# Block-softmax denominators: a floor carried in the value tile's sum columns, and a transposed layout for the per-block outputs

A Trainium2 kernel in raw Bass, reviewed for correctness before it was run.

## The reference

~~~python
import numpy as np
import jax
import jax.numpy as jnp
def _softmax(x, axis=-1):
    return jax.nn.softmax(x, axis=axis)
def _gelu(x):
    return jax.nn.gelu(x, approximate=True)
def _silu(x):
    return jax.nn.silu(x)
def _sigmoid(x):
    return jax.nn.sigmoid(x)
def _layernorm(x, axis=-1, eps=1e-05):
    m = jnp.mean(x, axis=axis, keepdims=True)
    v = jnp.var(x, axis=axis, keepdims=True)
    return (x - m) / jnp.sqrt(v + eps)
def _scatter_add(tgt, idx, src, axis=0):
    return tgt.at[idx].add(src)
def _segment_sum(src, seg, n):
    return jax.ops.segment_sum(src, seg, n)
kernel_name = 'mk_seq_preln_d1_jaxref_r8_23317b'
def setup_inputs(seed: int=0):
    np.random.seed(seed)
    _w = jnp.asarray
    def _L0_attn_setup():
        import jax, jax.numpy as jnp
        import numpy as np
        B_ = 2
        S_ = 256
        H_ = 256
        NH = 16
        HD = H_ // NH
        BS = 32
        SCALE = 1.0 / np.sqrt(HD).astype(np.float32)
        def _split_heads(x):
            b, s, _ = x.shape
            return x.reshape(b, s, NH, HD).transpose(0, 2, 1, 3)
        def _attn(q, k, v):
            b, h, s, d = q.shape
            nb = s // BS
            kb = k.reshape(b, h, nb, BS, d)
            vb = v.reshape(b, h, nb, BS, d)
            scores = jnp.einsum('bhsd,bhjkd->bhsjk', q, kb) * SCALE
            qi = jnp.arange(s)
            bi = qi // BS
            bj = jnp.arange(nb)
            kidx = bj[:, None] * BS + jnp.arange(BS)[None, :]
            diag_mask = (bi[:, None, None] == bj[None, :, None]) & (kidx[None] > qi[:, None, None])
            scores = jnp.where(diag_mask[None, None], -jnp.inf, scores)
            w = jax.nn.softmax(scores.astype(jnp.float32), axis=-1)
            include = (bj[None, :] <= bi[:, None]).astype(w.dtype)
            w = w * include[None, None, :, :, None]
            out = jnp.einsum('bhsjk,bhjkd->bhsd', w, vb)
            norm = jnp.sum(w, axis=(-2, -1), keepdims=False)[..., None]
            return out / (norm + 1e-06)
        key = jax.random.key(seed)
        ks = jax.random.split(key, 5)
        return {'hidden_states': jax.random.normal(ks[0], (B_, S_, H_), dtype=jnp.float32), 'Wq': jax.random.normal(ks[1], (H_, H_), dtype=jnp.float32) * 0.02, 'Wk': jax.random.normal(ks[2], (H_, H_), dtype=jnp.float32) * 0.02, 'Wv': jax.random.normal(ks[3], (H_, H_), dtype=jnp.float32) * 0.02, 'Wo': jax.random.normal(ks[4], (H_, H_), dtype=jnp.float32) * 0.02}
    _L0_attn_in = _L0_attn_setup()
    def _L0_ffn_setup():
        import jax, jax.numpy as jnp
        import numpy as np
        NUM_EXPERTS = 8
        TOP_K = 2
        MODEL_DIM = 256
        INTER_DIM = 128
        GATE_SCALE = 1.0
        UP_SCALE = 0.0
        key = jax.random.key(seed)
        k1, k2, k3, k4 = jax.random.split(key, 4)
        hidden_states = jax.random.normal(k1, (2, 256, MODEL_DIM), jnp.float32)
        router_gate = jax.random.normal(k2, (NUM_EXPERTS, MODEL_DIM), jnp.float32) * 0.02
        expert_gate_up = jax.random.normal(k3, (NUM_EXPERTS, MODEL_DIM, 2 * INTER_DIM), jnp.float32) * 0.02
        expert_down = jax.random.normal(k4, (NUM_EXPERTS, INTER_DIM, MODEL_DIM), jnp.float32) * 0.02
        return {'hidden_states': hidden_states, 'router_gate': router_gate, 'expert_gate_up': expert_gate_up, 'expert_down': expert_down}
    _L0_ffn_in = _L0_ffn_setup()
    _d = {'L0_attn_hidden_states': _L0_attn_in['hidden_states'], 'L0_attn_Wq': _L0_attn_in['Wq'], 'L0_attn_Wk': _L0_attn_in['Wk'], 'L0_attn_Wv': _L0_attn_in['Wv'], 'L0_attn_Wo': _L0_attn_in['Wo'], 'L0_ffn_router_gate': _L0_ffn_in['router_gate'], 'L0_ffn_expert_gate_up': _L0_ffn_in['expert_gate_up'], 'L0_ffn_expert_down': _L0_ffn_in['expert_down']}
    _x0 = _d['L0_attn_hidden_states']
    _d['L0_attn_hidden_states'] = jax.random.normal(jax.random.fold_in(jax.random.key(seed), 1), (8, 256, 256), dtype=_x0.dtype)
    del _x0
    return _d
def reference(L0_attn_hidden_states, L0_attn_Wq, L0_attn_Wk, L0_attn_Wv, L0_attn_Wo, L0_ffn_router_gate, L0_ffn_expert_gate_up, L0_ffn_expert_down):
    def _L0_attn_ref(hidden_states, Wq, Wk, Wv, Wo):
        import jax, jax.numpy as jnp
        import numpy as np
        B_ = 2
        S_ = 256
        H_ = 256
        NH = 16
        HD = H_ // NH
        BS = 32
        SCALE = 1.0 / np.sqrt(HD).astype(np.float32)
        def _split_heads(x):
            b, s, _ = x.shape
            return x.reshape(b, s, NH, HD).transpose(0, 2, 1, 3)
        def _attn(q, k, v):
            b, h, s, d = q.shape
            nb = s // BS
            kb = k.reshape(b, h, nb, BS, d)
            vb = v.reshape(b, h, nb, BS, d)
            scores = jnp.einsum('bhsd,bhjkd->bhsjk', q, kb) * SCALE
            qi = jnp.arange(s)
            bi = qi // BS
            bj = jnp.arange(nb)
            kidx = bj[:, None] * BS + jnp.arange(BS)[None, :]
            diag_mask = (bi[:, None, None] == bj[None, :, None]) & (kidx[None] > qi[:, None, None])
            scores = jnp.where(diag_mask[None, None], -jnp.inf, scores)
            w = jax.nn.softmax(scores.astype(jnp.float32), axis=-1)
            include = (bj[None, :] <= bi[:, None]).astype(w.dtype)
            w = w * include[None, None, :, :, None]
            out = jnp.einsum('bhsjk,bhjkd->bhsd', w, vb)
            norm = jnp.sum(w, axis=(-2, -1), keepdims=False)[..., None]
            return out / (norm + 1e-06)
        q = _split_heads(hidden_states @ Wq.T)
        k = _split_heads(hidden_states @ Wk.T)
        v = _split_heads(hidden_states @ Wv.T)
        o = _attn(q, k, v)
        b, h, s, d = o.shape
        merged = o.transpose(0, 2, 1, 3).reshape(b, s, h * d)
        return merged @ Wo.T
    def _L0_ffn_ref(hidden_states, router_gate, expert_gate_up, expert_down):
        import jax, jax.numpy as jnp
        import numpy as np
        NUM_EXPERTS = 8
        TOP_K = 2
        MODEL_DIM = 256
        INTER_DIM = 128
        GATE_SCALE = 1.0
        UP_SCALE = 0.0
        orig_shape = hidden_states.shape
        hs = hidden_states.reshape(-1, orig_shape[-1])
        T = hs.shape[0]
        logits = hs @ router_gate.T
        probs = jax.nn.softmax(logits.astype(jnp.float32), axis=-1)
        topk_scores, topk_idx = jax.lax.top_k(probs, TOP_K)
        topk_scores = topk_scores / jnp.sum(topk_scores, axis=-1, keepdims=True)
        scores_f = topk_scores.T.reshape(-1).astype(hs.dtype)
        ids_f = topk_idx.T.reshape(-1)
        order = jnp.argsort(ids_f)
        sorted_ids = ids_f[order]
        scores_sorted = scores_f[order]
        token_slots = order % T
        x = hs[token_slots]
        inter = jnp.zeros((x.shape[0], 2 * INTER_DIM), x.dtype)
        for e in range(NUM_EXPERTS):
            m = (sorted_ids == e)[:, None]
            inter = inter + jnp.where(m, x, 0) @ expert_gate_up[e]
        gate = inter[..., 0::2]
        up = inter[..., 1::2]
        h = (up + UP_SCALE) * jax.nn.silu(gate * GATE_SCALE)
        out_rows = jnp.zeros((x.shape[0], MODEL_DIM), x.dtype)
        for e in range(NUM_EXPERTS):
            m = (sorted_ids == e)[:, None]
            out_rows = out_rows + jnp.where(m, h, 0) @ expert_down[e]
        out = jnp.zeros_like(hs).at[token_slots].add(out_rows * scores_sorted[:, None])
        return out.reshape(orig_shape)
    x = L0_attn_hidden_states
    x = x + _L0_attn_ref(_layernorm(x, axis=-1), L0_attn_Wq, L0_attn_Wk, L0_attn_Wv, L0_attn_Wo)
    x = x + _L0_ffn_ref(_layernorm(x, axis=-1), L0_ffn_router_gate, L0_ffn_expert_gate_up, L0_ffn_expert_down)
    return x
_drawn_inputs = setup_inputs
def setup_inputs(seed=0):
    import zlib
    import numpy as np
    out = dict(_drawn_inputs(seed))
    spreads = {}
    factors = {'L0_attn_Wq': 8.0,
     'L0_attn_Wk': 8.0,
     'L0_attn_Wv': 3.244,
     'L0_attn_Wo': 3.295,
     'L0_ffn_router_gate': 7.638,
     'L0_ffn_expert_gate_up': 6.636,
     'L0_ffn_expert_down': 6.643}
    for name, (base, spread) in spreads.items():
        noise = np.random.default_rng([zlib.crc32(name.encode()), seed]).standard_normal(out[name].shape)
        drawn = base * np.exp(spread * noise) if base else spread * noise
        out[name] = jnp.asarray(drawn.astype(out[name].dtype))
    for name, factor in factors.items():
        out[name] = (out[name] * factor).astype(out[name].dtype)
    return out
~~~

## The kernel before

This version passed the check below.

Parts that the change does not touch are left out, as marked.

~~~python
from contextlib import ExitStack
import concourse.bass as bass
from concourse import mybir
ALU = mybir.AluOpType
ACT = mybir.ActivationFunctionType
AX = mybir.AxisListType
F32 = mybir.dt.float32
F32R = mybir.dt.float32r
BF16 = mybir.dt.bfloat16
P = 128
NB = 8
S = 256
TT = S // P
H = 256
KT = H // P
NH = 16
HD = H // NH
BS = 32
NBLK = S // BS
BPT = P // BS
NE = 8
NI = 128
EPS = 1e-5
SCALE = 0.25
MASKED = -1.0e30
Q_PART = [0, 1, 2, 0, 1, 0]
K_PART = [0, 0, 0, 1, 1, 2]
NPART = 3
DOT_ROWS = len(Q_PART) * HD
MAX_ROWS = NBLK * NPART
STACK = DOT_ROWS + MAX_ROWS
NC_ = BPT + NBLK
SC = NC_ * BS
VW = HD + 1
PW = BPT * VW
CONSTS = 224
TRIPS = 2
SP_ORDER = (
    "xload1 w0.0-1 xres0 xload2 qP0 kP0 w0.2 stack0 xload3 qP1 w0.3 kP1 w0.4 stack1 mS0 w0.5 qP2 kP2 "
    "w0.6-8 mS1 stack2 w0.9-10 qP3 w0.11 kP3 w0.12 xres1 stack3",
    "xload4 mS2 qP4 kP4 dx0.0-1 xres2 stack4",
    "mS6 dx4.0 xres6 dx4.1 mS7 dx5.0 xres7 dx5.1 dx6.0-1 dx7.0-1",
)
ACT_ORDER = (
# ... lines 45 to 56 left out
POOL_ORDER = (
# ... lines 58 to 65 left out
DVE_ORDER = (
# ... lines 67 to 76 left out
PE_ORDER = (
# ... lines 78 to 91 left out
SHARED = ("oT", "dn", "wo", "xT", "q", "k", "x2T", "rt", "lt", "sT", "sb", "gu", "mT", "v")
PER = {"A": 8, "B": 8, "PV": 8, "dn": 2, "gu": 8, "sb": 4}
class Seq:
# ... lines 95 to 105 left out
    def minus(self, n):
        return Seq(self.trip, self.base - n)
def wait(eng, sem, value):
    if isinstance(value, int) and value <= 0:
        return
# ... lines 111 to 142 left out
BANK, BEFORE = shared_banks()
def preln_block_attention_moe(nc, x, wqkv, wo, wr, wgu, wdn, consts, tables, blocks, selc, out, parts_d, max_d):
    with ExitStack() as ctx:
        def sb(name, shape, dt):
            return ctx.enter_context(nc.sbuf_tensor(name, shape, dt))
        def pb(name):
            return ctx.enter_context(nc.psum_tensor(name, [P, 512], F32))
        def sem(name):
            return ctx.enter_context(nc.semaphore(name))
        wqkv_h, wqkv_l = (sb(f"wqkv_{n}", [P, KT, 3 * H], F32R) for n in "hl")
        wo_h, wo_l = (sb(f"wo_{n}", [P, KT, H], F32R) for n in "hl")
        wgu_h, wgu_l = (sb(f"wgu_{n}", [P, NE, KT, 2, NI], F32R) for n in "hl")
        wdn_h, wdn_l = (sb(f"wdn_{n}", [P, NE, H], F32R) for n in "hl")
        wr_sb = sb("wr_sb", [P, KT, NE], F32)
        wr_parts = sb("wr_parts", [P, KT, 2, NE], F32R)
        raw = [sb(f"raw{n}", [P, 3 * H], F32) for n in range(2)]
        cst = sb("cst", [P, CONSTS], F32)
        ident_f = cst[:, 0:P]
        excluded = cst[:, P:P + NC_]
        norm = cst[:, P + NC_:P + NC_ + TT]
        before = cst[:, 152:216].rearrange("p (a b) -> p a b", a=NE)
        add_parts = cst[0:2 * NE, 216:CONSTS]
        tables_b = sb("tables_b", [P, 3, P], BF16)
        ident_b, mask_a, mask_b = (tables_b[:, n, :] for n in range(3))
        sel = sb("sel", [MAX_ROWS, NE, P], BF16)
        minus_half = sb("minus_half", [P, TT], F32)
        x_sb = sb("x_sb", [P, TT, H], F32)
        stats = [sb(f"stats{n}", [P, TT, 6], F32) for n in range(2)]
        mv = [sb(f"mv{n}", [P, TT, 2], F32) for n in range(2)]
        veps = [sb(f"veps{n}", [P, TT], F32) for n in range(2)]
        rstd = [sb(f"rstd{n}", [P, TT], F32) for n in range(2)]
        xn = sb("xn", [P, TT, H], F32)
        xt_h, xt_l = (sb(f"xt_{n}", [P, KT, S], F32R) for n in "hl")
        parts = sb("parts", [P, 2, KT, NPART, S], BF16)
        rest = [sb(f"rest{n}", [P, KT, S], F32) for n in range(2)]
        QS = [sb(f"QS{n}", [STACK, NH, S], BF16) for n in range(2)]
        KS = [sb(f"KS{n}", [STACK, NH, S], BF16) for n in range(2)]
        VB = [sb(f"VB{n}", [P, TT, NH, PW], F32) for n in range(2)]
        nmax = sb("nmax", [P, 16, NH], F32)
        mpart = sb("mpart", [P, NPART, 16 * NH], BF16)
        mrest = sb("mrest", [P, 16 * NH], F32)
        mt_sb = sb("mt_sb", [P, NPART, S], BF16)
        PT = [sb(f"PT{n}", [P, 2, SC], F32) for n in range(2)]
        lsum = sb("lsum", [P, 2, NC_], F32)
        linv = sb("linv", [P, 2, NC_], F32)
        oblk = sb("oblk", [P, 2, NC_, HD], F32)
        o_sb = sb("o_sb", [P, TT, H], F32)
        ot_h, ot_l = (sb(f"ot_{n}", [P, KT, S], F32R) for n in "hl")
        xres = sb("xres", [P, TT, H], F32)
        x1 = [sb(f"x1{n}", [P, TT, H], F32) for n in range(2)]
        xn2 = sb("xn2", [P, TT, H], F32)
        x2_h, x2_l = (sb(f"x2_{n}", [P, KT, S], F32R) for n in "hl")
        lparts = sb("lparts", [2 * NE, S], F32)
        logit = sb("logit", [P, TT, NE], F32)
        lmax = sb("lmax", [P, TT], F32)
        ldiff = sb("ldiff", [P, TT, NE], F32)
        lexp = sb("lexp", [P, TT, NE], F32)
        above = sb("above", [P, TT, NE, NE], F32)
        equal = sb("equal", [P, TT, NE, NE], F32)
        beats = sb("beats", [P, TT, NE, NE], F32)
        rank = sb("rank", [P, TT, NE], F32)
# ... lines 204 to 216 left out
        SA = [pb(f"SA{n}") for n in range(2)]
        SB = [pb(f"SB{n}") for n in range(2)]
        PO = [pb(f"PO{n}") for n in range(2)]
        X = [pb(f"X{n}") for n in range(2)]
# ... lines 221 to 227 left out
        waits_met = sem("waits_met")
        v_cleared = sem("v_cleared")
        x_loaded, xres_loaded = sem("x_loaded"), sem("xres_loaded")
        stats_done = [sem(f"stats_done{n}") for n in range(2)]
        mv_done = [sem(f"mv_done{n}") for n in range(2)]
        veps_done = [sem(f"veps_done{n}") for n in range(2)]
        rstd_done = [sem(f"rstd_done{n}") for n in range(2)]
        xn_done, xn2_done, x1_done = sem("xn_done"), sem("xn2_done"), sem("x1_done")
        hi_copied = {s: sem(f"{s}_hi") for s in ("xT", "oT", "x2T", "q", "k")}
        rest_done, mid_done, low_done = sem("rest_done"), sem("mid_done"), sem("low_done")
        parts_stored = sem("parts_stored")
        stack_loaded = [sem(f"stack_loaded{n}") for n in range(2)]
        a_ready, a_max = sem("a_ready"), sem("a_max")
        m_high, m_rest, m_mid, m_low = sem("m_high"), sem("m_rest"), sem("m_mid"), sem("m_low")
        m_stored, m_loaded = sem("m_stored"), sem("m_loaded")
        b_ready, exp_done = sem("b_ready"), sem("exp_done")
        pv_ready, pv_drained = sem("pv_ready"), sem("pv_drained")
        sum_done, inv_done, o_done = sem("sum_done"), sem("inv_done"), sem("o_done")
        lmax_done, ldiff_done, lexp_done = sem("lmax_done"), sem("ldiff_done"), sem("lexp_done")
        cmp_done, tied_done, beats_done, rank_done = sem("cmp_done"), sem("tied_done"), sem("beats_done"), sem("rank_done")
        picked_done, psumm_done, pinv_done, score_done = sem("picked_done"), sem("psumm_done"), sem("pinv_done"), sem("score_done")
        s_high, s_rest, s_mid, s_low = sem("s_high"), sem("s_rest"), sem("s_mid"), sem("s_low")
        tanh_done, act_done, hid_done, hid_hi, hid_lo = sem("tanh_done"), sem("act_done"), sem("hid_done"), sem("hid_hi"), sem("hid_lo")
        out_stored = [sem(f"out_stored{n}") for n in range(2)]
        chunks = []
        for kt in range(KT):
            chunks.append((wqkv[:, kt, :], 3 * H, wqkv_h[:, kt, :], wqkv_l[:, kt, :]))
        N_QKV = len(chunks)
        chunks.append((wo.rearrange("p k n -> p (k n)"), KT * H,
                       wo_h[:, :, :].rearrange("p k n -> p (k n)"), wo_l[:, :, :].rearrange("p k n -> p (k n)")))
        N_WO = len(chunks)
        for e in range(NE):
            v = [w[:, e:e + 1].rearrange("p e k g n -> p (e k g n)") for w in (wgu, wgu_h[:, :, :, :, :], wgu_l[:, :, :, :, :])]
            chunks.append((v[0], KT * 2 * NI, v[1], v[2]))
        N_GU = len(chunks)
# ... lines 263 to 265 left out
        N_DN = len(chunks)
# ... lines 267 to 276 left out
        def _(sp):
# ... lines 278 to 282 left out
            sp.sem_inc(out_stored[1], 1)
            sp.dma_start(cst[:, :], consts).then_inc(consts_loaded, 16)
            load_chunk(0)
            load_chunk(1)
            sp.dma_start(tables_b[:, :, :], tables.bitcast(BF16).rearrange("p (a n) -> p a n", a=3)).then_inc(tables_loaded, 16)
            sp.dma_start(wr_sb[:, :, :], wr).then_inc(wr_loaded, 16)
            for n in range(2):
                ind = blocks.bitcast(BF16).unsqueeze(1).to_broadcast([MAX_ROWS, NH, S])
                sp.dma_start(KS[n][DOT_ROWS:STACK, :, :], ind).then_inc(blocks_loaded, 16)
            sp.dma_start(sel[:, :, :].rearrange("p e n -> p (e n)"), selc.bitcast(BF16)).then_inc(sel_loaded, 16)
            for stage, b, k in walk(sp, SP_ORDER):
                if stage == "w":
                    load_chunk(k + 2)
                if stage == "xload":
                    wait(sp, xn_done, b.times(TT))
                    stand_alone(sp)
                    sp.dma_start(x_sb[:, :, :], row(x_v, b)).then_inc(x_loaded, 16)
                if stage == "xres":
                    wait(sp, x1_done, b.times(TT))
                    stand_alone(sp)
                    sp.dma_start(xres[:, :, :], row(x_v, b)).then_inc(xres_loaded, 16)
                if stage in ("qP", "kP"):
# ... lines 305 to 307 left out
                    if n == 0 and not (b.trip is None and b.base < 2):
                        wait(sp, stack_loaded[b.parity], b.pairs(16 * 12))
                        stand_alone(sp)
                    sp.dma_start(parts_d[b.parity, n].rearrange("(t q) p s -> q t (p s)", q=P),
# ... lines 312 to 341 left out
        def _(act):
            def split_hi(n):
                act.wait_ge(raw_loaded[n % 2], 16 * (n // 2 + 1))
                nc.scalar.copy(chunks[n][2], raw[n % 2][:, 0:chunks[n][1]]).then_inc(hi_split, 1)
            for stage, b, k in walk(act, ACT_ORDER):
                if stage == "w":
                    split_hi(k)
                if stage == "w" and k == 1:
                    act.wait_ge(wr_loaded, 16)
                    nc.scalar.copy(wr_parts[:, :, 0, :], wr_sb[:, :, :]).then_inc(wr_split, 1)
                if stage in ("xS", "oS", "x2S"):
# ... lines 353 to 355 left out
                    reader, n = {"xT": ("v", 1), "oT": ("wo", 1), "x2T": ("gu", NE)}[product]
                    act.wait_ge(ready[product], b.times(1, 1))
                    wait(act, ready[reader], b.times(n))
                    nc.scalar.copy(hi[:, :, :], bank[:, :].rearrange("p (k s) -> p k s", k=KT))\
                        .then_inc(hi_copied[product], 1)
                if stage in ("qS", "kS"):
                    product, n = ("q", 0) if stage == "qS" else ("k", 1)
                    bank = x_bank(product, b)
                    act.wait_ge(ready[product], b.times(1, 1))
                    wait(act, parts_stored, b.times(16 * 2))
                    nc.scalar.copy(parts[:, n, :, 0, :], bank[:, :].rearrange("p (k s) -> p k s", k=KT))\
                        .then_inc(hi_copied[product], 1)
                if stage == "vS":
                    bank = x_bank("v", b)
                    act.wait_ge(ready["v"], b.times(1, 1))
                    if b.trip is None and b.base < 2:
                        act.wait_ge(v_cleared, (BPT + 1) * (b.base + 1))
                    else:
                        act.wait_ge(pv_ready, b.times(8, -8))
                    for j in range(BPT):
                        q = slice(BS * j, BS * (j + 1))
                        dst = VB[b.parity][q, :, :, VW * j:VW * j + HD]
                        src = bank[q, :].rearrange("p (t h d) -> p t h d", t=TT, h=NH)
                        last = nc.scalar.copy(dst, src)
                    last.then_inc(drained["v"], 1)
                if stage == "mS":
                    bank = x_bank("mT", b)[:, :].bitcast(BF16)
                    act.wait_ge(ready["mT"], b.times(1, 1))
                    wait(act, m_stored, b.times(16))
                    nc.scalar.copy(mt_sb[:, :, :], bank[:, 0:NPART * S].rearrange("p (a s) -> p a s", a=NPART))\
                        .then_inc(drained["mT"], 1)
                if stage == "ex":
                    if k >= 2 or not (b.trip is None and b.base == 0):
                        act.wait_ge(pv_ready, b.times(8, k - 1))
                    for h in (2 * k, 2 * k + 1):
                        act.wait_ge(b_ready, b.times(NH, h + 1))
                        nc.scalar.activation(PT[k % 2][:, h % 2, :], SB[h % 2][:, 0:SC], ACT.Exp, scale=SCALE)\
                            .then_inc(exp_done, 1)
                if stage == "lS":
                    bank = x_bank("rt", b)
                    act.wait_ge(ready["rt"], b.times(1, 1))
                    wait(act, ready["lt"], b.times(1))
                    nc.scalar.copy(lparts[:, :], bank[0:2 * NE, 0:S]).then_inc(drained["rt"], 1)
                if stage == "top":
                    act.wait_ge(ldiff_done, b.times(1, 1))
                    wait(act, picked_done, b.times(1))
                    nc.scalar.activation(lexp[:, :, :], ldiff[:, :, :], ACT.Exp).then_inc(lexp_done, 1)
                if stage == "sS":
                    bank = x_bank("sT", b)[:, :].bitcast(BF16)
                    act.wait_ge(ready["sT"], b.times(1, 1))
                    wait(act, ready["sb"], b.times(4))
                    nc.scalar.copy(st_sb[:, :], bank[0:MAX_ROWS, 0:S]).then_inc(drained["sT"], 1)
                if stage == "bS":
                    bank = x_bank("sb", b, k)
                    act.wait_ge(ready["sb"], b.times(4, k + 1))
                    if not (b.trip is None and b.base == 0):
                        act.wait_ge(drained["gu"], b.times(NE, 2 * k + 2 - NE))
                    nc.scalar.copy(sbc[:, 2 * k:2 * k + 2, :], bank[:, :].rearrange("p (e s) -> p e s", e=2))\
                        .then_inc(drained["sb"], 1)
                if stage == "th":
                    bank = x_bank("gu", b, k)
                    act.wait_ge(ready["gu"], b.times(NE, k + 1))
                    if k >= 2 or not (b.trip is None and b.base == 0):
                        act.wait_ge(drained["gu"], b.times(NE, k - 1))
                    nc.scalar.activation(th[k % 2][:, :], bank[:, 0:S], ACT.Tanh, scale=0.5).then_inc(tanh_done, 1)
                if stage == "hs":
                    act.wait_ge(hid_done, b.times(NE, k + 1))
                    wait(act, ready["dn"], b.times(TT))
                    nc.scalar.copy(hid_h[:, k, :], hid[k % 2][:, :]).then_inc(hid_hi, 1)
        @block.gpsimd
        def _(pool):
            nc.gpsimd.memset(minus_half[:, :], -0.5).then_inc(half_set, 1)
            nc.gpsimd.memset(nmax[:, NC_:16, :], 0.0).then_inc(half_set, 1)
            pool.wait_ge(half_set, 2)
            for stage, b, k in walk(pool, POOL_ORDER):
                if stage == "z":
                    for n in range(2):
                        if n:
                            pool.wait_ge(v_cleared, n * (BPT + 1))
                        nc.gpsimd.memset(VB[n][:, :, :, :], 0.0).then_inc(v_cleared, 1)
                        for j in range(BPT):
                            pool.wait_ge(v_cleared, n * (BPT + 1) + 1 + j)
                            nc.gpsimd.memset(VB[n][BS * j:BS * (j + 1), :, :, VW * j + HD:VW * (j + 1)], 1.0)\
                                .then_inc(v_cleared, 1)
                    pool.wait_ge(v_cleared, 2 * (BPT + 1))
                if stage in ("ln", "res"):
                    n = 0 if stage == "ln" else 1
                    pool.wait_ge(mv_done[n], b.times(TT, TT))
                    wait(pool, xn2_done if n else xn_done, b.times(TT))
                    stand_alone(pool)
                    nc.gpsimd.tensor_scalar(veps[n][:, :], mv[n][:, :, 1], EPS, None, ALU.add)\
                        .then_inc(veps_done[n], 1)
                    pool.wait_ge(veps_done[n], b.times(1, 1))
                    nc.gpsimd.tensor_tensor(rstd[n][:, :], veps[n][:, :], minus_half[:, :], ALU.pow)\
                        .then_inc(rstd_done[n], 1)
                if stage in ("qP", "kP"):
                    n = 0 if stage == "qP" else 1
                    pool.wait_ge(rest_done, b.times(2, n + 1))
                    wait(pool, parts_stored, b.times(16 * 2))
                    stand_alone(pool)
                    nc.gpsimd.tensor_copy(parts[:, n, :, 1, :], rest[n][:, :, :]).then_inc(mid_done, 1)
                    pool.wait_ge(mid_done, b.times(2, n + 1))
                    nc.gpsimd.tensor_tensor(parts[:, n, :, 2, :], rest[n][:, :, :], parts[:, n, :, 1, :],
                                            ALU.subtract).then_inc(low_done, 1)
                if stage == "ms":
                    m = nmax[:, :, :].rearrange("p c h -> p (c h)")
                    pool.wait_ge(a_max, b.times(NH, NH))
                    wait(pool, ready["mT"], b.times(1))
                    stand_alone(pool)
                    nc.gpsimd.tensor_copy(mpart[:, 0, :], m).then_inc(m_high, 1)
                    pool.wait_ge(m_high, b.times(1, 1))
                    nc.gpsimd.tensor_tensor(mrest[:, :], m, mpart[:, 0, :], ALU.subtract).then_inc(m_rest, 1)
                    pool.wait_ge(m_rest, b.times(1, 1))
                    stand_alone(pool)
                    nc.gpsimd.tensor_copy(mpart[:, 1, :], mrest[:, :]).then_inc(m_mid, 1)
                    pool.wait_ge(m_mid, b.times(1, 1))
                    nc.gpsimd.tensor_tensor(mpart[:, 2, :], mrest[:, :], mpart[:, 1, :], ALU.subtract)\
                        .then_inc(m_low, 1)
                if stage == "top":
                    pool.wait_ge(score_done, b.times(1, 1))
                    wait(pool, ready["sT"], b.times(1))
                    stand_alone(pool)
                    nc.gpsimd.tensor_copy(spart[:, :, 0, :], score[:, :, :]).then_inc(s_high, 1)
                    pool.wait_ge(s_high, b.times(1, 1))
                    nc.gpsimd.tensor_tensor(srest[:, :, :], score[:, :, :], spart[:, :, 0, :], ALU.subtract)\
                        .then_inc(s_rest, 1)
                    pool.wait_ge(s_rest, b.times(1, 1))
                    stand_alone(pool)
                    nc.gpsimd.tensor_copy(spart[:, :, 1, :], srest[:, :, :]).then_inc(s_mid, 1)
                    pool.wait_ge(s_mid, b.times(1, 1))
                    nc.gpsimd.tensor_tensor(spart[:, :, 2, :], srest[:, :, :], spart[:, :, 1, :], ALU.subtract)\
# ... lines 487 to 495 left out
                if stage == "hl":
                    pool.wait_ge(hid_hi, b.times(NE, k + 1))
                    pool.wait_ge(hid_done, b.times(NE, k + 1))
                    wait(pool, ready["dn"], b.times(TT))
                    nc.gpsimd.tensor_tensor(hid_l[:, k, :], hid[k % 2][:, :], hid_h[:, k, :].bitcast(F32),
                                            ALU.subtract).then_inc(hid_lo, 1)
        @block.vector
        def _(dve):
# ... lines 504 to 508 left out
            def layernorm_stats(n, b, src):
                for t in range(TT):
                    nc.vector.bn_stats(stats[n][:, t, :], src[:, t, :]).then_inc(stats_done[n], 1)
                for t in range(TT):
                    dve.wait_ge(stats_done[n], b.times(TT, t + 1))
                    stand_alone(dve)
                    nc.vector.bn_aggr(mv[n][:, t, :], stats[n][:, t, :]).then_inc(mv_done[n], 1)
            def normalise(n, b, dst, src, done):
                dve.wait_ge(rstd_done[n], b.times(1, 1))
                for t in range(TT):
                    nc.vector.tensor_scalar(dst[:, t, :], src[:, t, :], mv[n][:, t, 0:1], rstd[n][:, t:t + 1],
                                            ALU.subtract, ALU.mult).then_inc(done, 1)
            for stage, b, k in walk(dve, DVE_ORDER):
                if stage == "w" and k == 2:
                    dve.wait_ge(wr_split, 1)
                    nc.vector.tensor_tensor(wr_parts[:, :, 1, :], wr_sb[:, :, :], wr_parts[:, :, 0, :].bitcast(F32),
                                            ALU.subtract).then_inc(wr_split, 1)
                if stage == "ln":
                    dve.wait_ge(x_loaded, b.times(16, 16))
                    layernorm_stats(0, b, x_sb)
                if stage == "nx":
                    wait(dve, ready["xT"], b.times(1))
                    normalise(0, b, xn, x_sb, xn_done)
                if stage == "w":
                    split_lo(k)
                if stage in ("xS", "oS", "x2S"):
# ... lines 535 to 538 left out
                    dve.wait_ge(hi_copied[product], b.times(1, 1))
                    wait(dve, ready[reader], b.times(n))
                    nc.vector.tensor_tensor(lo[:, :, :], bank[:, :].rearrange("p (k s) -> p k s", k=KT),
                                            hi[:, :, :].bitcast(F32), ALU.subtract).then_inc(drained[product], 1)
                if stage in ("qS", "kS"):
                    product, n = ("q", 0) if stage == "qS" else ("k", 1)
                    bank = x_bank(product, b)
                    dve.wait_ge(hi_copied[product], b.times(1, 1))
                    wait(dve, low_done, b.times(2))
                    nc.vector.tensor_tensor(rest[n][:, :, :], bank[:, :].rearrange("p (k s) -> p k s", k=KT),
                                            parts[:, n, :, 0, :], ALU.subtract)\
                        .then_inc(rest_done, 1)
                if stage == "am":
                    if k == 0:
                        wait(dve, m_low, b.times(1))
                    for h in (2 * k, 2 * k + 1):
                        dve.wait_ge(a_ready, b.times(NH, h + 1))
                        nc.vector.tensor_reduce(nmax[:, 0:NC_, h], SA[h % 2][:, 0:SC]
                                                .rearrange("p (c s) -> p c s", s=BS), AX.X, ALU.max, negate=True)\
                            .then_inc(a_max, 1)
                if stage == "o":
                    po = PO[k % 2][:, 0:2 * NC_ * VW].rearrange("p (h c v) -> p h c v", h=2, v=VW)
                    dve.wait_ge(pv_ready, b.times(8, k + 1))
                    wait(dve, inv_done, b.times(8, k))
                    nc.vector.tensor_tensor(lsum[:, :, :], po[:, :, :, HD],
                                            excluded.unsqueeze(1).to_broadcast([P, 2, NC_]), ALU.add)\
                        .then_inc(sum_done, 1)
                    dve.wait_ge(sum_done, b.times(8, k + 1))
                    wait(dve, pv_drained, b.times(8, k))
                    nc.vector.reciprocal(linv[:, :, :], lsum[:, :, :]).then_inc(inv_done, 1)
                    dve.wait_ge(inv_done, b.times(8, k + 1))
                    wait(dve, o_done, b.times(16, 2 * k))
                    for h in range(2):
                        last = nc.vector.tensor_tensor(oblk[:, h, :, :], po[:, h, :, 0:HD],
                                                linv[:, h, :].unsqueeze(2).to_broadcast([P, NC_, HD]), ALU.mult)
                    last.then_inc(pv_drained, 1)
                    dve.wait_ge(pv_drained, b.times(8, k + 1))
                    if k == 0:
                        wait(dve, ready["oT"], b.times(1))
                    for t, c in ((0, slice(NBLK, NC_)), (1, slice(0, NBLK))):
                        nc.vector.tensor_reduce(
                            o_sb[:, t, 2 * HD * k:2 * HD * (k + 1)].rearrange("p (h d) -> p h d", h=2),
                            oblk[:, :, c, :].rearrange("p h c d -> p h d c"), AX.X, ALU.add).then_inc(o_done, 1)
                if stage == "res":
                    bank = x_bank("wo", b)
                    y = x1[b.parity]
                    dve.wait_ge(ready["wo"], b.times(1, 1))
                    dve.wait_ge(xres_loaded, b.times(16, 16))
                    if not (b.trip is None and b.base < 2):
                        dve.wait_ge(out_stored[b.parity], b.pairs(16 * TT, b.parity))
                    for t in range(TT):
                        nc.vector.scalar_tensor_tensor(out=y[:, t, :], in0=bank[:, H * t:H * (t + 1)],
                                                       scalar=norm[:, t:t + 1], in1=xres[:, t, :],
                                                       op0=ALU.mult, op1=ALU.add).then_inc(x1_done, 1)
                    dve.wait_ge(x1_done, b.times(TT, TT))
                    layernorm_stats(1, b, y)
                if stage == "nm":
                    wait(dve, ready["x2T"], b.times(1))
                    normalise(1, b, xn2, x1[b.parity], xn2_done)
                if stage == "top":
                    bank = x_bank("lt", b)
                    dve.wait_ge(ready["lt"], b.times(1, 1))
                    nc.vector.tensor_copy(logit[:, :, :], bank[:, 0:TT * NE].rearrange("p (t e) -> p t e", t=TT))\
                        .then_inc(drained["lt"], 1)
                    dve.wait_ge(drained["lt"], b.times(1, 1))
                    nc.vector.tensor_reduce(lmax[:, :], logit[:, :, :], AX.X, ALU.max).then_inc(lmax_done, 1)
                    dve.wait_ge(lmax_done, b.times(1, 1))
                    wait(dve, lexp_done, b.times(1))
                    nc.vector.tensor_tensor(ldiff[:, :, :], logit[:, :, :],
                                            lmax[:, :].unsqueeze(2).to_broadcast([P, TT, NE]), ALU.subtract)\
                        .then_inc(ldiff_done, 1)
                    for t in range(TT):
                        mine = logit[:, t, :].unsqueeze(2).to_broadcast([P, NE, NE])
                        other = logit[:, t, :].unsqueeze(1).to_broadcast([P, NE, NE])
                        nc.vector.tensor_tensor(equal[:, t], other, mine, ALU.is_equal).then_inc(cmp_done, 1)
                        nc.vector.tensor_tensor(above[:, t], other, mine, ALU.is_gt).then_inc(cmp_done, 1)
                    dve.wait_ge(cmp_done, b.times(2 * TT, 2 * TT))
                    nc.vector.tensor_tensor(equal[:, :, :, :], equal[:, :, :, :],
                                            before.unsqueeze(1).to_broadcast([P, TT, NE, NE]), ALU.mult)\
                        .then_inc(tied_done, 1)
                    dve.wait_ge(tied_done, b.times(1, 1))
                    nc.vector.tensor_tensor(beats[:, :, :, :], equal[:, :, :, :], above[:, :, :, :], ALU.add)\
                        .then_inc(beats_done, 1)
                    dve.wait_ge(beats_done, b.times(1, 1))
                    nc.vector.tensor_reduce(rank[:, :, :], beats[:, :, :, :], AX.X, ALU.add).then_inc(rank_done, 1)
                    dve.wait_ge(rank_done, b.times(1, 1))
                    dve.wait_ge(lexp_done, b.times(1, 1))
                    nc.vector.scalar_tensor_tensor(out=picked[:, :, :], in0=rank[:, :, :], scalar=1.5,
                                                   in1=lexp[:, :, :], op0=ALU.is_lt, op1=ALU.mult)\
                        .then_inc(picked_done, 1)
                    dve.wait_ge(picked_done, b.times(1, 1))
                    nc.vector.tensor_reduce(psumm[:, :], picked[:, :, :], AX.X, ALU.add).then_inc(psumm_done, 1)
                    dve.wait_ge(psumm_done, b.times(1, 1))
                    wait(dve, s_low, b.times(1))
                    wait(dve, s_rest, b.times(1))
                    nc.vector.reciprocal(pinv[:, :], psumm[:, :]).then_inc(pinv_done, 1)
                    dve.wait_ge(pinv_done, b.times(1, 1))
                    nc.vector.tensor_tensor(score[:, :, :], picked[:, :, :],
                                            pinv[:, :].unsqueeze(2).to_broadcast([P, TT, NE]), ALU.mult)\
                        .then_inc(score_done, 1)
                if stage == "gd":
# ... lines 640 to 644 left out
                    nc.vector.scalar_tensor_tensor(out=gsil[k % 2][:, :], in0=th[k % 2][:, :], scalar=1.0,
                                                   in1=bank[:, 0:S], op0=ALU.add, op1=ALU.mult).then_inc(act_done, 1)
                    last = nc.vector.scalar_tensor_tensor(out=ups[k % 2][:, :], in0=bank[:, S:2 * S], scalar=0.5,
                                                          in1=sbc[:, k, :], op0=ALU.mult, op1=ALU.mult)
# ... lines 649 to 800 left out
                                              lambda a, kt: (x2_h, x2_l)[a][:, kt, :], range(KT), True, True)
                    last.then_inc(ready["gu"], 1)
                if stage == "dn":
                    if b.trip is None and b.base == 0:
                        pe.wait_ge(lo_split, N_DN)
                    pe.wait_ge(hid_lo, b.times(NE, NE))
                    last = three_products(bank[:, 0:H], lambda a, e: (hid_h, hid_l)[a][:, e, P * k:P * (k + 1)],
                                          lambda a, e: (wdn_h, wdn_l)[a][:, e, :], range(NE), True, True)
                    last.then_inc(ready["dn"], 1)
def constants():
    import numpy as np
    c, tab = np.zeros((P, CONSTS), np.float32), np.zeros((P, 3 * P), np.float32)
    p = np.arange(P)
    c[:, 0:P] = np.eye(P)
    blk = p // BS
    own = np.concatenate([np.repeat((BPT + blk)[:, None], NBLK, 1), np.repeat(blk[:, None], BPT, 1)], 1)
    j = np.concatenate([np.arange(NBLK), np.arange(BPT)])[None, :]
    c[:, P:P + NC_] = j > own
    for t in range(TT):
        c[:, P + NC_ + t] = 1.0 / (BPT * t + blk + 1 + 1e-6)
    e = np.arange(NE)
    c[:, 152:216] = (e[None, :] < e[:, None]).reshape(-1)[None, :]
    q, k = p[:, None], p[None, :]
    c[0:2 * NE, 216:CONSTS] = np.arange(2 * NE)[:, None] % NE == e[None, :]
    tab[:, 0:P] = np.eye(P)
    tab[:, P:2 * P] = np.where((q // BS == k // BS) & (k > q), MASKED, 0.0)
    tab[:, 2 * P:3 * P] = np.where(q > k, MASKED, 0.0)
    r = np.arange(MAX_ROWS)
    i = ((np.arange(S)[None, :] // BS) == (r[:, None] % NBLK)).astype(np.float32)
    s = np.zeros((MAX_ROWS, NE, P), np.float32)
    for n in r:
        s[n, n % NE, :] = 1.0
    return c, *((a.reshape(len(a), -1).view(np.uint32) >> 16).astype(np.uint16).view(np.float32) for a in (tab, i, s))
def kernel(L0_attn_hidden_states, L0_attn_Wq, L0_attn_Wk, L0_attn_Wv, L0_attn_Wo, L0_ffn_router_gate,
           L0_ffn_expert_gate_up, L0_ffn_expert_down):
    import numpy as np
    import concourse.bacc as bacc
    from concourse.bass_utils import run_bass_kernel_spmd
    def on_partitions(w):
        return w.T.reshape(KT, P, -1).transpose(1, 0, 2)
    wqkv = np.concatenate([on_partitions(np.asarray(w)) for w in (L0_attn_Wq, L0_attn_Wk, L0_attn_Wv)], 2)
    wgu = np.asarray(L0_ffn_expert_gate_up).reshape(NE, KT, P, NI, 2).transpose(2, 0, 1, 4, 3)
    c, t, i, s = constants()
    arrays = {
        "x": np.asarray(L0_attn_hidden_states), "wqkv": wqkv, "wo": on_partitions(np.asarray(L0_attn_Wo)),
        "wr": on_partitions(np.asarray(L0_ffn_router_gate)), "wgu": wgu,
        "wdn": np.asarray(L0_ffn_expert_down).transpose(1, 0, 2), "consts": c,
        "tables": t, "blocks": i, "selc": s,
    }
    arrays = {n: np.ascontiguousarray(a) for n, a in arrays.items()}
    nc = bacc.Bacc("TRN2", target_bir_lowering=False, num_devices=1)
    args = {n: nc.dram_tensor(n, a.shape, F32, kind="ExternalInput").ap() for n, a in arrays.items()}
    args["out"] = nc.dram_tensor("out", (NB, S, H), F32, kind="ExternalOutput").ap()
    args["parts_d"] = nc.dram_tensor("parts_d", (2, 2, H, NPART, S), BF16, kind="Internal").ap()
    args["max_d"] = nc.dram_tensor("max_d", (NPART, NBLK, NH, S), BF16, kind="Internal").ap()
# ... lines 856 to 859 left out
~~~

## The change

The normaliser of each (query, key block) pair comes out of the PV matmul in an extra column of `VB`. Future blocks have a zero sum, so the older code added a constant `excluded` table before taking the reciprocal. This version puts `FLOOR = 1.0e-30` in the sum columns of the rows that do not belong to the block, so every sum is positive and the reciprocal can read PSUM directly, which saves one vector instruction and one semaphore per head pair. `oblk` is also stored with the block index innermost, so that the final reduction over blocks reads contiguous elements.

~~~diff
--- before.py
+++ after.py
@@ -22,8 +22,9 @@
 NI = 128
 EPS = 1e-5
 SCALE = 0.25
 MASKED = -1.0e30
+FLOOR = 1.0e-30
 Q_PART = [0, 1, 2, 0, 1, 0]
 K_PART = [0, 0, 0, 1, 1, 2]
 NPART = 3
 DOT_ROWS = len(Q_PART) * HD
@@ -157,9 +158,8 @@
         wr_parts = sb("wr_parts", [P, KT, 2, NE], F32R)
         raw = [sb(f"raw{n}", [P, 3 * H], F32) for n in range(2)]
         cst = sb("cst", [P, CONSTS], F32)
         ident_f = cst[:, 0:P]
-        excluded = cst[:, P:P + NC_]
         norm = cst[:, P + NC_:P + NC_ + TT]
         before = cst[:, 152:216].rearrange("p (a b) -> p a b", a=NE)
         add_parts = cst[0:2 * NE, 216:CONSTS]
         tables_b = sb("tables_b", [P, 3, P], BF16)
@@ -182,11 +182,10 @@
         mpart = sb("mpart", [P, NPART, 16 * NH], BF16)
         mrest = sb("mrest", [P, 16 * NH], F32)
         mt_sb = sb("mt_sb", [P, NPART, S], BF16)
         PT = [sb(f"PT{n}", [P, 2, SC], F32) for n in range(2)]
-        lsum = sb("lsum", [P, 2, NC_], F32)
         linv = sb("linv", [P, 2, NC_], F32)
-        oblk = sb("oblk", [P, 2, NC_, HD], F32)
+        oblk = sb("oblk", [P, 2, HD, NC_], F32)
         o_sb = sb("o_sb", [P, TT, H], F32)
         ot_h, ot_l = (sb(f"ot_{n}", [P, KT, S], F32R) for n in "hl")
         xres = sb("xres", [P, TT, H], F32)
         x1 = [sb(f"x1{n}", [P, TT, H], F32) for n in range(2)]
@@ -241,9 +240,9 @@
         m_high, m_rest, m_mid, m_low = sem("m_high"), sem("m_rest"), sem("m_mid"), sem("m_low")
         m_stored, m_loaded = sem("m_stored"), sem("m_loaded")
         b_ready, exp_done = sem("b_ready"), sem("exp_done")
         pv_ready, pv_drained = sem("pv_ready"), sem("pv_drained")
-        sum_done, inv_done, o_done = sem("sum_done"), sem("inv_done"), sem("o_done")
+        inv_done, o_done = sem("inv_done"), sem("o_done")
         lmax_done, ldiff_done, lexp_done = sem("lmax_done"), sem("ldiff_done"), sem("lexp_done")
         cmp_done, tied_done, beats_done, rank_done = sem("cmp_done"), sem("tied_done"), sem("beats_done"), sem("rank_done")
         picked_done, psumm_done, pinv_done, score_done = sem("picked_done"), sem("psumm_done"), sem("pinv_done"), sem("score_done")
         s_high, s_rest, s_mid, s_low = sem("s_high"), sem("s_rest"), sem("s_mid"), sem("s_low")
@@ -368,9 +367,9 @@
                 if stage == "vS":
                     bank = x_bank("v", b)
                     act.wait_ge(ready["v"], b.times(1, 1))
                     if b.trip is None and b.base < 2:
-                        act.wait_ge(v_cleared, (BPT + 1) * (b.base + 1))
+                        act.wait_ge(v_cleared, (BPT + 2) * (b.base + 1))
                     else:
                         act.wait_ge(pv_ready, b.times(8, -8))
                     for j in range(BPT):
                         q = slice(BS * j, BS * (j + 1))
@@ -430,15 +429,18 @@
             for stage, b, k in walk(pool, POOL_ORDER):
                 if stage == "z":
                     for n in range(2):
                         if n:
-                            pool.wait_ge(v_cleared, n * (BPT + 1))
+                            pool.wait_ge(v_cleared, n * (BPT + 2))
                         nc.gpsimd.memset(VB[n][:, :, :, :], 0.0).then_inc(v_cleared, 1)
+                        pool.wait_ge(v_cleared, n * (BPT + 2) + 1)
+                        sums = VB[n][:, :, :, :].rearrange("p t h (j v) -> p (t h j) v", v=VW)
+                        nc.gpsimd.memset(sums[:, :, HD], FLOOR).then_inc(v_cleared, 1)
                         for j in range(BPT):
-                            pool.wait_ge(v_cleared, n * (BPT + 1) + 1 + j)
+                            pool.wait_ge(v_cleared, n * (BPT + 2) + 2 + j)
                             nc.gpsimd.memset(VB[n][BS * j:BS * (j + 1), :, :, VW * j + HD:VW * (j + 1)], 1.0)\
                                 .then_inc(v_cleared, 1)
-                    pool.wait_ge(v_cleared, 2 * (BPT + 1))
+                    pool.wait_ge(v_cleared, 2 * (BPT + 2))
                 if stage in ("ln", "res"):
                     n = 0 if stage == "ln" else 1
                     pool.wait_ge(mv_done[n], b.times(TT, TT))
                     wait(pool, xn2_done if n else xn_done, b.times(TT))
@@ -558,28 +560,23 @@
                             .then_inc(a_max, 1)
                 if stage == "o":
                     po = PO[k % 2][:, 0:2 * NC_ * VW].rearrange("p (h c v) -> p h c v", h=2, v=VW)
                     dve.wait_ge(pv_ready, b.times(8, k + 1))
-                    wait(dve, inv_done, b.times(8, k))
-                    nc.vector.tensor_tensor(lsum[:, :, :], po[:, :, :, HD],
-                                            excluded.unsqueeze(1).to_broadcast([P, 2, NC_]), ALU.add)\
-                        .then_inc(sum_done, 1)
-                    dve.wait_ge(sum_done, b.times(8, k + 1))
                     wait(dve, pv_drained, b.times(8, k))
-                    nc.vector.reciprocal(linv[:, :, :], lsum[:, :, :]).then_inc(inv_done, 1)
+                    nc.vector.reciprocal(linv[:, :, :], po[:, :, :, HD]).then_inc(inv_done, 1)
                     dve.wait_ge(inv_done, b.times(8, k + 1))
                     wait(dve, o_done, b.times(16, 2 * k))
                     for h in range(2):
-                        last = nc.vector.tensor_tensor(oblk[:, h, :, :], po[:, h, :, 0:HD],
+                        last = nc.vector.tensor_tensor(oblk[:, h, :, :].rearrange("p d c -> p c d"), po[:, h, :, 0:HD],
                                                 linv[:, h, :].unsqueeze(2).to_broadcast([P, NC_, HD]), ALU.mult)
                     last.then_inc(pv_drained, 1)
                     dve.wait_ge(pv_drained, b.times(8, k + 1))
                     if k == 0:
                         wait(dve, ready["oT"], b.times(1))
                     for t, c in ((0, slice(NBLK, NC_)), (1, slice(0, NBLK))):
                         nc.vector.tensor_reduce(
                             o_sb[:, t, 2 * HD * k:2 * HD * (k + 1)].rearrange("p (h d) -> p h d", h=2),
-                            oblk[:, :, c, :].rearrange("p h c d -> p h d c"), AX.X, ALU.add).then_inc(o_done, 1)
+                            oblk[:, :, :, c], AX.X, ALU.add).then_inc(o_done, 1)
                 if stage == "res":
                     bank = x_bank("wo", b)
                     y = x1[b.parity]
                     dve.wait_ge(ready["wo"], b.times(1, 1))
@@ -812,11 +809,8 @@
     c, tab = np.zeros((P, CONSTS), np.float32), np.zeros((P, 3 * P), np.float32)
     p = np.arange(P)
     c[:, 0:P] = np.eye(P)
     blk = p // BS
-    own = np.concatenate([np.repeat((BPT + blk)[:, None], NBLK, 1), np.repeat(blk[:, None], BPT, 1)], 1)
-    j = np.concatenate([np.arange(NBLK), np.arange(BPT)])[None, :]
-    c[:, P:P + NC_] = j > own
     for t in range(TT):
         c[:, P + NC_ + t] = 1.0 / (BPT * t + blk + 1 + 1e-6)
     e = np.arange(NE)
     c[:, 152:216] = (e[None, :] < e[:, None]).reshape(-1)[None, :]
~~~

## The check

The check is the build for the chip, then a run in the instruction-level simulator with its race detector on. The run must end, and the outputs must be finite and agree with the reference within bounds. The ways it can end:

A. it passes
B. a data race: two accesses to the same memory (SBUF, PSUM or DRAM) that nothing orders, a PSUM bank conflict among them
C. a semaphore race: a wait that different increments can meet, or an increment or clear that is not ordered with a wait and can change what the wait sees
D. deadlock or hang: instructions wait on each other for ever, whether the build finds the cycle, the simulator stops, or the run times out
E. NaN or inf turns up in an output or on the way
F. wrong values: finite, but they differ from the reference by more than the check allows
G. a read of memory that was never written or still holds another tile's data, or an access out of bounds
H. the build refuses the kernel: no space, an operand or instruction that the hardware rules do not allow, or a check of the builder such as low-precision accumulation
I. the chip stops the program with an error

## The review, before the run

**Zero sums, the riskiest place.** A future block has P = exp(0.25·(−1e30 + …)) = 0 on its own rows. Its sum is therefore 1e-30·ΣP over the other 96 keys of the same key tile.
- The output has twelve chunks of 17: query tile 1 against 8 key blocks, and query tile 0 against 4. This is three 128-key by 128-query products.
- Key tile 0 always contains block 0, which every query includes. Key tile 1 is paired only with query tile 1, which always includes block 4.
- An included block has its own maximum subtracted, so it contributes at least about 1. The smallest sum is about 1e-30, a normal fp32 number, and `linv` is at most about 1e30.
- The numerator of a future block is P = 0 times V plus P times 0.0, which is exactly 0. The product 0·1e30 is 0. Even a residue of 1e-38 from the exponential would leave only about 1e-8.
- Included blocks gain at most about 1e-28 on a sum near 1 or more, which rounds away.

**Sum columns stay intact.** ACT's `vS` writes `VW * j:VW * j + HD`, which excludes column `HD`, so the floor and the ones survive every batch.

**The strided memset.** In `p t h (j v) -> p (t h j) v` the strides are 1088, 68, 17 and 1. Since 4·17 = 68 and 16·68 = 1088, the merge is legal. `sums[:, :, HD]` is 128 elements at step 17, inside the row of 2176.

**`v_cleared` counts.** Each buffer now gives 1 zero + 1 floor + 4 ones = 6 = `BPT + 2`.
- For n = 0 the floor waits for 1, the ones wait for 2, 3, 4 and 5, and the count ends at 6. For n = 1 the zero memset waits for 6, the floor for 7, the ones for 8 to 11, and the count ends at 12.
- ACT waits for 6 and 12 through `(BPT + 2) * (b.base + 1)`. The final Pool wait is 12.
- Each Pool write that overlaps an earlier one waits for it. Only Pool increments, one at a time, so no wait can be met by the wrong increment.

**`linv`.** The reciprocal rewrites it after `wait(dve, pv_drained, b.times(8, k))`, which covers the multiplies of the previous step. The dropped `inv_done` wait protected only `lsum`, which is gone.

**PO banks.** The reciprocal reads PSUM after `pv_ready` reaches `8·b + k + 1`. The multiplies follow `inv_done`, and the last one increments `pv_drained`. Any PE reuse gated on `pv_drained` is therefore also after the reciprocal. VectorE may read strided fp32 PSUM, and each instruction has one PSUM tensor input. The reciprocal still sits behind two waits, as before.

**`oblk`.** Shape `[P, 2, HD, NC_]`, written through `rearrange("p d c -> p c d")` as [P, 12, 16] with steps 1 and 12, matching `po[:, h, :, 0:HD]` and the broadcast `linv`.
- All 384 elements are written.
- The reduction reads `oblk[:, :, :, c]` as [P, 2, 16, 8] or [P, 2, 16, 4] over X, and the output is [P, 2, 16]. The slices still map chunks 8–11 to tile 0 and 0–7 to tile 1.
- Reuse is still ordered by `wait(dve, o_done, b.times(16, 2 * k))`, with two increments per step and 16 per batch. The reduction still waits on `pv_drained`.

**Removed names.** `excluded`, `lsum`, `sum_done` and `own` have no remaining use in the code shown. `blk` is still defined for `norm`, whose offset `P + NC_` is unchanged, and the old columns of `cst` are simply zero.

**Precision of the PV matmul.** `PT` and `VB` are F32, and 1e-30 is well above the smallest normal number. Splitting it into high and low parts would keep it nonzero.

**Least trust.** The floor in the sum columns deserves the least trust. It relies on every key tile having an included block and on the future numerators being zero. Both hold above. The omitted PE lines could still name a removed semaphore, but `pv_drained` is the natural gate there.

Chances: A 93%, B 1%, C 1%, D 1%, E 1.5%, F 1%, G 0.5%, H 1%, I 0%.

Forecast: A.

## The result

The version passed the check. It also gave the right result on a Trainium2 chip.

## Which parts matter

Each of these was run through the same check:

- the change without its part at lines 245 to 372 (from `sum_done, inv_done, o_done = sem("sum_done"), sem("inv_done"), sem("o_`) of the kernel before: passed the check
- the change without its part at lines 434 to 440 (from `pool.wait_ge(v_cleared, n * (BPT + 1))`) of the kernel before: deadlocked ("DeadlockException: Deadlock detected! / simulate(): machine quiescent with 9 timeline(s) still parked — deadlock: /   core 0 I-1465: parked on SemWait { wait: SyncWait { sync_type: semaphore, id: 159, ant_name: Some("rest_done"), wait_mode: sem_ge_imm, wait_value: Some(3), wait_reg: None }, receive_overhead_ns: 8 }")

## Why

**Counts on `v_cleared`.** Each `VB` buffer is now cleared by one zero memset, one floor memset and four ones memsets. That is 6 = `BPT + 2` increments, so the count ends at 6 and then 12. Pool's waits follow: the floor waits for 1 (7 in the second buffer), and the ones wait for 2 to 5 (8 to 11). In the printed code only Pool increments it, and every Pool write that overlaps an earlier one waits for it.

The run that kept the old Pool code shows how a half-made change breaks. Pool then makes 5 increments per buffer, 10 in all, while ACT waits for `(BPT + 2) * (b.base + 1)`. For batch 0 that is 6, which the zero memset of the second buffer supplies. For batch 1 it is 12, which never comes, so ACT stops in `vS`.

The quoted message shows a wait for `rest_done` at 3. This fits Pool's `pool.wait_ge(rest_done, b.times(2, n + 1))` in `qP` of batch 1, since 2 + 1 = 3. The increment is due from DVE's `qS` of batch 1, which first needs `hi_copied["q"]` from ACT's `qS` of that batch. `ACT_ORDER` is not printed, so the link from the stopped `vS` to that `qS` cannot be read, and only one of nine parked timelines is named.

**ACT's wait has slack.** The run that kept 5 and 10 in ACT passed. At 5, the last ones memset of buffer 0 may be open; at 10, the last two of buffer 1. ACT's own write needs only the zero memset, counts 1 and 7, because it writes `VW * j:VW * j + HD` and never column `HD`. The matmul that reads column `HD` must then be ordered after Pool by another path. Pool's closing `pool.wait_ge(v_cleared, 2 * (BPT + 2))` ahead of later Pool stages that feed the scores is a candidate, but the orders and PE lines are left out.

**A slip on Pool.** Leaving the ones waits at `+ 1 + j` would leave no wait between the floor memset and the first ones memset, which write shared bytes. Not run.

**The sums.** A future block has P = 0 on its own rows, so its sum is 1e-30 times the other P of the key tile. Key tile 0 always holds included block 0. Key tile 1 meets only query tile 1, which includes block 4. An included block has its own maximum subtracted, so the sum is at least about 1e-30 and its reciprocal at most about 1e30, both finite. The numerator adds only zeros, so the product is 0. Included sums gain at most about 1e-28, below fp32 rounding. With 0.0 in place of the floor, the sum would be 0; if its reciprocal comes out as infinity, 0 times infinity gives NaN. Not run: the run without the floor deadlocked, so it tests the count and not the numerics.

**`linv` and `oblk`.** The reciprocal waits for `pv_drained` at `b.times(8, k)`, after the last multiplies that read `linv`. The dropped `inv_done` wait protected only `lsum`. The reciprocal reads PSUM before `pv_drained` rises, because the multiplies wait for `inv_done`. `oblk` is written through `"p d c -> p c d"` and reduced over `c` with the same slices as before, so values and order match. No run removed these parts alone.

## On a chip

This version also gave the right result on a Trainium2 chip, which covers the tiny sums and large reciprocals for the inputs used. One right run does not prove ordering under every timing. The Trainium skill's VectorE page warns that a value one Vector instruction has just written can be read stale by the next without a semaphore, and the code keeps the `inv_done` and `pv_drained` waits between such pairs.

## The review in hindsight

The forecast of A was right. Two steps decided it: the recount to 6 and 12, and the argument that every key tile holds an included block, so no sum is zero.

There is one real gap. The review says "ACT waits for 6 and 12 through `(BPT + 2) * (b.base + 1)`" and stops there. It does not ask which of those increments ACT's write needs, nor what orders the PV matmul's read of the ones and floor columns after Pool's memsets. The run with 5 and 10 passed, so the check does not depend on ACT waiting for the last ones memsets. The printed slice `VW * j:VW * j + HD` already shows that ACT never touches the sum column. The PE side is left out, so that reader could not have been traced to the end.

It rightly reasoned that the dropped `inv_done` wait served only the removed `lsum`.

## What to carry to other kernels

When a step is added to a sequence that counts up one semaphore, recount every wait on it, on every engine and for every buffer. In the run with the old Pool code a wait for 12 against 10 increments deadlocked, although the first wait, for 6, could still be met by the next buffer's memset. The stall may be reported on another semaphore, so count the edited one first. A variant that deadlocks says nothing about the numerics it also changed.
